# Two routed-expert layers with gated linear attention between them

A Trainium2 kernel in raw Bass, and a series of changes to it. Each change is traced through the code, then its result is given.

SP loads the token tiles into `rows`. The Vector engine and ScalarE normalise them, and the Pool's indirect DMAs in `sort_rows` write each row to its expert's slot in `slots_in`, which SP has filled beforehand from `fill`. An expert pass runs over 46 slot tiles per layer: SP loads a 24-place `ring`, the PE transposes and multiplies through PSUM banks, ScalarE and the Vector engine apply bias and relu, and the Pool scatters results by token id to `x1` or `out`. Between the two expert passes, eight attention steps run over the reloaded rows. Counting semaphores order all of this, among them `ids_ready`, `rows_sorted`, `xT_copied` and `xnT_ready`.

## The inputs

The reference program's inputs, by name, type and shape:

~~~text
L0_attn_x: float32 [4, 1024, 128]
L0_attn_Wq: float32 [128, 128]
L0_attn_Wk: float32 [128, 128]
L0_attn_Wv: float32 [128, 128]
L0_attn_Wo: float32 [128, 128]
L0_attn_gamma: float32 [128]
L0_attn_beta: float32 [128]
L0_attn_Wg1: float32 [128, 8]
L0_attn_Wg2: float32 [8, 128]
L0_ffn_Wr: float32 [8, 128]
L0_ffn_br: float32 [8]
L0_ffn_W1: float32 [8, 512, 128]
L0_ffn_b1: float32 [8, 512]
L0_ffn_W2: float32 [8, 128, 512]
L0_ffn_b2: float32 [8, 128]
~~~

## The kernel

This version passes the check below. Parts that the changes do not touch are left out, as marked.

~~~python
from collections import namedtuple
from contextlib import ExitStack
import numpy as np
import concourse.bass as bass
from concourse import mybir
F32 = mybir.dt.float32
BF16 = mybir.dt.bfloat16
I32 = mybir.dt.int32
ALU = mybir.AluOpType
ACT = mybir.ActivationFunctionType
AX_X = mybir.AxisListType.X
P = 128
BATCH, SEQ, D = 4, 1024, 128
STEPS = SEQ // P
TOKEN_TILES = BATCH * STEPS
EXPERTS, FF = 8, 512
FB = FF // P
GROUPS = 2
GROUP_STEPS = STEPS // GROUPS
GROUP_TILES = TOKEN_TILES // GROUPS
SLOT_TILES = GROUP_TILES + EXPERTS - 1
LAYER_TILES = GROUPS * SLOT_TILES
LAYERS = 2
UNITS = LAYERS * GROUPS
NO_TOKEN = BATCH * SEQ
HEADS = 16
HD = D // HEADS
PAIRS = HEADS // 2
UH = HD * HD
UW = HEADS * UH
EPS = 1e-5
ROW = 272
ID_AT = 2 * D
RING = 24
W1_BUFS = 4
LOAD_SEMS = 8
SCATTER_SEMS = 12
ROUND = 1.5 * 2.0 ** 23
RSQRT_MAGIC = float(0x5F3759DF + 0x00800000)
ROOT_3_8 = float(np.sqrt(3 / 8))
CONST = {}
_at = 0
for _name, _width in (("ident", P), ("carry_mask", P), ("decay_q", P), ("decay_k", P), ("decay_c", 1),
                      ("upper", P), ("ones", P), ("not_first", EXPERTS * GROUP_TILES),
# ... lines 45 to 47 left out
CONST_W = _at
Step = namedtuple("Step", "n par")
BIAS_W = FF + D
def step(k):
    return Step(k, k % 2)
def wait(eng, sem, value):
    if value > 0:
        eng.wait_ge(sem, value)
class Chain:
    def __init__(self, eng, sem):
        self.eng, self.sem, self.k = eng, sem, 0
# ... lines 59 to 62 left out
def build(nc, x, w1t, bias, w2t, wrt, br, wqkv, wg1t, wg2, wo, gamma, beta, decay, const, out):
    with ExitStack() as ctx:
        def sb(name, shape, dt=F32):
            return ctx.enter_context(nc.sbuf_tensor(name, shape, dt))
        def pb(name, shape=(P, 512)):
            return ctx.enter_context(nc.psum_tensor(name, list(shape), F32))
        def sem(name):
            return ctx.enter_context(nc.semaphore(name))
        slots_in = [nc.dram_tensor(f"slots_in{u}", (SLOT_TILES * P, ROW), F32, kind="Internal").ap() for u in range(UNITS)]
        x1 = nc.dram_tensor("x1", (BATCH * SEQ, D), F32, kind="Internal").ap()
        rows = sb("rows", [P, TOKEN_TILES * ROW])
        ring = sb("ring", [P, RING * ROW])
        w1_ring = [sb(f"w1_ring{i}", [P, FF]) for i in range(W1_BUFS)]
        w2_sb = sb("w2_sb", [P, EXPERTS * FF])
        b1_rows = sb("b1_rows", [EXPERTS, FF])
        b1_t = sb("b1_t", [P, EXPERTS * FB])
        b2_sb = sb("b2_sb", [P, EXPERTS * D])
        b1_cur = [sb(f"b1_cur{i}", [P, FB]) for i in range(2)]
        slot_xT = [sb(f"slot_xT{i}", [P, P]) for i in range(2)]
# ... lines 82 to 128 left out
        AHEAD, OUTPUT, ROUTED = 0, BATCH, 2 * BATCH
        LN_W = max(3 * BATCH, GROUP_TILES)
# ... lines 131 to 135 left out
        def cst(name, rows_=P):
            a, w = CONST[name]
            return const_sb[0:rows_, a:a + w]
        ident = cst("ident")
        onehot = cst("upper")
        per_batch = lambda ap, w=D: ap.rearrange("p (b d) -> p b d", b=BATCH)
        rows_v = rows[:, :].rearrange("p (t w) -> p t w", w=ROW)
        row_of = lambda t: rows[:, t * ROW:(t + 1) * ROW]
        x_of = lambda t: rows[:, t * ROW:t * ROW + D]
        n_of = lambda t: rows[:, t * ROW + D:t * ROW + 2 * D]
        x_of_step = lambda s: rows_v[:, s * BATCH:(s + 1) * BATCH, 0:D]
        in_ring = lambda G, lo=0, hi=ROW: ring[:, G % RING * ROW + lo:G % RING * ROW + hi]
        ids_in_ring = lambda G: in_ring(G, ID_AT, ID_AT + 1).bitcast(I32)
        x_loaded = [sem(f"x_loaded{c}") for c in range(STEPS)]
        const_loaded, decay_loaded = sem("const_loaded"), sem("decay_loaded")
        router_loaded, attn_w_loaded = sem("router_loaded"), sem("attn_w_loaded")
# ... lines 152 to 158 left out
        logits_added0 = [sem(f"logits_added0_{g}") for g in range(GROUPS)]
        ln_chain0 = [sem(f"ln_chain0_{g}") for g in range(GROUPS)]
        route_chain, onehot_ready, counts_ready, counts_read, slots_known, owners_known = (
            by_unit("route_chain"), by_unit("onehot_ready"), by_unit("counts_ready"), by_unit("counts_read"),
            by_unit("slots_known"), by_unit("owners_known"))
        rows_sorted = by_unit("rows_sorted")
        slot_loaded = [sem(f"slot_loaded{r}") for r in range(LOAD_SEMS)]
        scattered = [sem(f"scattered{r}") for r in range(SCATTER_SEMS)]
        w1_loaded = [sem(f"w1_loaded{r}") for r in range(W1_BUFS)]
        xT_ready, xT_copied, b1_copied = sem("xT_ready"), sem("xT_copied"), sem("b1_copied")
        up_a, up_b, relu_a, relu_b = sem("up_a"), sem("up_b"), sem("relu_a"), sem("relu_b")
        down_done, biased, y_done = sem("down_done"), sem("biased"), sem("y_done")
        ln_chain, ln_ready, xn_done, xnT_ready, xnT_copied = (
            sem("ln_chain"), sem("ln_ready"), sem("xn_done"), sem("xnT_ready"), sem("xnT_copied"))
        qkv_ready, qkv_done, gate_ready, gate_done = sem("qkv_ready"), sem("qkv_done"), sem("gate_ready"), sem("gate_done")
        outer_done, kd_done, qT_ready, qdT_done = sem("outer_done"), sem("kd_done"), sem("qT_ready"), sem("qdT_done")
# ... lines 175 to 177 left out
        on_done, onT_ready, onT_copied, gated, wo_ready, res_done = (
            sem("on_done"), sem("onT_ready"), sem("onT_copied"), sem("gated"),
            sem("wo_ready"), sem("res_done"))
        b2_halved, carry_aged = sem("b2_halved"), sem("carry_aged")
        delta_masked = sem("delta_masked")
        first_outer_done, table_loaded = sem("first_outer_done"), sem("table_loaded")
        WARM0, WARM1 = 3, 4
        TURNS = range(-1, STEPS)
        ln_turn = lambda k: max(k + 1, 0)
        EARLY_SCATTERS = 6
        ROUTE_TURN = GROUP_STEPS - 1 + 3
        xT_bank, bank_a, bank_b, y_bank = bank[0], bank[1], bank[2], bank[6]
        counts_bank = bank[5]
        router_bank = [bank[4], bank[7]]
        SMALL = 11
        wait_scattered = lambda eng, G: eng.wait_ge(scattered[G % SCATTER_SEMS], 16 * (G // SCATTER_SEMS + 1))
        layer_of = lambda G: G // LAYER_TILES
        unit_of = lambda G: G // SLOT_TILES
# ... lines 196 to 207 left out
        def _(sp):
            by_step = lambda ap: ap.rearrange("(b c p) d -> p c b d", b=BATCH, p=P)
            x_v, x1_v = by_step(x), by_step(x1)
            for c in range(STEPS):
                sp.dma_start(x_of_step(c), x_v[:, c]).then_inc(x_loaded[c], 16)
            def fill_slots(u):
                sp.dma_start(slots_in[u].rearrange("(p t) w -> p t w", p=P),
                             fill[:, :].unsqueeze(1).to_broadcast([P, SLOT_TILES, ROW])).then_inc(slots_filled[u], 16)
            sp.wait_ge(fill_ready, 3)
            fill_slots(0)
            fill_slots(1)
            def load_slot(G):
                u = unit_of(G)
                if first_of_unit(G):
                    sp.wait_ge(rows_sorted[u], 16 * GROUP_TILES)
                if G >= RING:
                    wait_scattered(sp, G - RING)
                at = (G - u * SLOT_TILES) * P
                sp.dma_start(in_ring(G), slots_in[u][at:at + P, :]).then_inc(slot_loaded[G % LOAD_SEMS], 16)
            def load_w1(G):
                if first_of_unit(G):
                    sp.wait_ge(owners_known[unit_of(G)], 1)
                k = G % LAYER_TILES
                e = sp.value_load(owner_ff[0:1, k:k + 1], min_val=0, max_val=(EXPERTS - 1) * FF)
                wait(sp, up_b, G - W1_BUFS + 1)
                sp.dma_start(w1_ring[G % W1_BUFS][:, :], w1t[:, bass.ds(e, FF)]).then_inc(w1_loaded[G % W1_BUFS], 16)
            def load_x1(c):
                sp.dma_start(x_of_step(c), x1_v[:, c]).then_inc(x_loaded[c], 16)
            SLOTS_AHEAD, W1_AHEAD, X1_AT = 6, 3, 32
            def loads(first, end, hooks):
                for G in range(first - SLOTS_AHEAD, end):
                    if G in hooks:
                        hooks[G]()
                    if G + SLOTS_AHEAD < end:
                        load_slot(G + SLOTS_AHEAD)
                    if first <= G + W1_AHEAD < end:
                        load_w1(G + W1_AHEAD)
            def first_group_back():
                for G in range(SLOT_TILES):
                    wait_scattered(sp, G)
                for c in range(GROUP_STEPS):
                    load_x1(c)
            loads(0, LAYER_TILES, {X1_AT: first_group_back})
            for G in range(SLOT_TILES, LAYER_TILES):
                wait_scattered(sp, G)
            for c in range(GROUP_STEPS, STEPS):
                load_x1(c)
            fill_slots(2)
            fill_slots(3)
            loads(LAYER_TILES, LAYERS * LAYER_TILES, {})
            for G in range(LAYERS * LAYER_TILES - SCATTER_SEMS, LAYERS * LAYER_TILES):
                wait_scattered(sp, G)
        @block.gpsimd
        def _(pool):
            pool.memset(fill[:, 0:ID_AT], 0.0).then_inc(fill_ready, 1)
            pool.memset(fill[:, ID_AT + 1:ROW], 0.0).then_inc(fill_ready, 1)
            pool.memset(fill[:, ID_AT:ID_AT + 1].bitcast(I32), NO_TOKEN).then_inc(fill_ready, 1)
            pool.memset(rows_v[:, :, ID_AT + 1:ROW], 0.0).then_inc(ids_ready, 1)
            pool.memset(carry[:, :], 0.0).then_inc(carry_done, 1)
            def sort_rows(u):
                pool.wait_ge(rows_kept, (u + 1) * GROUP_STEPS)
                pool.wait_ge(ids_ready, 2)
                pool.wait_ge(slots_known[u], 1)
                pool.wait_ge(slots_filled[u], 16)
                for t in range(GROUP_TILES):
                    pool.indirect_dma_start(
                        slots_in[u], bass.IndirectOffsetOnAxis(ap=slot_of[u][:, t:t + 1], axis=0),
                        row_of(u % GROUPS * GROUP_TILES + t), None).then_inc(rows_sorted[u], 16)
            def scatter(first, end):
                for G in range(first, end):
                    pool.wait_ge(y_done, G + 1)
                    if G >= SCATTER_SEMS:
                        wait_scattered(pool, G - SCATTER_SEMS)
                    pool.indirect_dma_start(
                        x1 if layer_of(G) == 0 else out, bass.IndirectOffsetOnAxis(ap=ids_in_ring(G), axis=0),
                        in_ring(G, 0, D), None, bounds_check=NO_TOKEN - 1,
                        oob_is_err=False).then_inc(scattered[G % SCATTER_SEMS], 16)
            def decay_keys(n):
                pool.wait_ge(qkv_done, BATCH * (n + 1))
                wait(pool, delta_ready, n - 1)
                pool.tensor_tensor(per_batch(kd[n % 2][:, :]),
                                   qkv[n % 2][:, :].rearrange("p (b w) -> p b w", b=BATCH)[:, :, D:2 * D],
                                   cst("decay_k").unsqueeze(1).to_broadcast([P, BATCH, D]), ALU.mult).then_inc(kd_done, 1)
            def update_carry(n):
                pool.wait_ge(delta_copied, n + 1)
                pool.tensor_tensor(per_batch(carry_new[:, :]), per_batch(carry_new[:, :]),
                                   cst("carry_mask").unsqueeze(1).to_broadcast([P, BATCH, D]),
                                   ALU.mult).then_inc(delta_masked, 1)
                pool.wait_ge(delta_masked, n + 1)
                pool.wait_ge(carry_aged, n + 1)
                pool.tensor_tensor(carry[:, :], carry[:, :], carry_new[:, :], ALU.add).then_inc(carry_done, 1)
            def outer_products(n):
                pool.wait_ge(qkv_done, BATCH * (n + 1))
                wait(pool, state_ready, PAIRS * (n - 1))
                for h in range(2):
                    if n > 0 or h > 0:
                        for b in range(BATCH):
                            last = outer_product(pool, n, h, b)
                        last.then_inc(outer_done, 1)
            sort_rows(0)
            sort_rows(1)
            scatter(0, LAYER_TILES)
            for n in range(STEPS):
                outer_products(n)
                if n + 1 < STEPS:
                    decay_keys(n)
                if n > 0:
                    update_carry(n - 1)
            sort_rows(2)
            scatter(LAYER_TILES, LAYER_TILES + EARLY_SCATTERS)
            sort_rows(3)
            scatter(LAYER_TILES + EARLY_SCATTERS, LAYERS * LAYER_TILES)
        @block.scalar
        def _(act):
            act.dma_start(const_sb[:, :], const).then_inc(const_loaded, 16)
            act.dma_start(wr_sb[:, :], wrt).then_inc(router_loaded, 16)
            act.dma_start(br_sb[:, :], br.partition_broadcast(P)).then_inc(router_loaded, 16)
# ... lines 325 to 336 left out
            act.dma_start(decay_sb[:, :], decay).then_inc(decay_loaded, 16)
            def normalise(dst, src, par, col, done):
                for b in range(BATCH):
                    nc.scalar.activation(dst[:, b * D:(b + 1) * D], src(b), ACT.Identity,
# ... lines 341 to 346 left out
            def expert_pass(l, between):
                base, end = l * LAYER_TILES, (l + 1) * LAYER_TILES
                def copy_xT(G):
                    act.wait_ge(xT_ready, G + 1)
                    wait(act, up_b, G - 1)
                    nc.scalar.activation(slot_xT[G % 2][:, :], xT_bank[:, 0:P], ACT.Copy).then_inc(xT_copied, 1)
                def copy_b1(G):
                    if first_of_unit(G):
                        act.wait_ge(owners_known[unit_of(G)], 1)
                    e = act.value_load(owner_fb[0:1, G - base:G - base + 1], min_val=0, max_val=(EXPERTS - 1) * FB)
                    wait(act, relu_b, G - 1)
                    wait(act, relu_a, G - 1)
                    nc.scalar.activation(b1_cur[G % 2][:, :], b1_t[:, bass.ds(e, FB)], ACT.Copy).then_inc(b1_copied, 1)
                def relu_first(G):
                    act.wait_ge(up_a, G + 1)
                    act.wait_ge(b1_copied, G + 1)
                    wait(act, down_done, G - 1)
                    for f in range(2):
                        last = nc.scalar.activation(hT_a[G % 2][:, f * P:(f + 1) * P], bank_a[:, f * P:(f + 1) * P], ACT.Relu,
                                                    bias=b1_cur[G % 2][:, f:f + 1])
                    last.then_inc(relu_a, 1)
                for G in range(base - 1, end):
                    if G - base in between:
                        between[G - base]()
                    if G + 1 < end:
                        copy_b1(G + 1)
                        copy_xT(G + 1)
                    if G >= base:
                        relu_first(G)
            def attn_front(s):
                act.wait_ge(xnT_ready, s.n + 1)
                wait(act, gate_ready, s.n - 1)
                nc.scalar.activation(xnT[s.par][:, :], bank[5][:, :], ACT.Copy).then_inc(xnT_copied, 1)
                if s.n >= 2:
                    age_carry(s.n - 2)
# ... lines 382 to 404 left out
            def normalise_routed(k):
                act.wait_ge(ln_ready, ln_turn(k) + 1)
                for b in range(BATCH):
                    t, col = (k - 2) * BATCH + b, ROUTED + b
                    last = nc.scalar.activation(n_of(t), x_of(t), ACT.Identity,
                                                bias=shift[k % 2][:, col:col + 1], scale=rstd[k % 2][:, col:col + 1])
                last.then_inc(rows_kept, 1)
            def age_carry(k):
                act.wait_ge(delta_ready, k + 1)
                act.wait_ge(carry_done, k + 1)
                act.wait_ge(inter_ready, k + 1)
                nc.scalar.activation(carry[:, :], carry[:, :], ACT.Copy, scale=cst("decay_c")).then_inc(carry_aged, 1)
                nc.scalar.activation(carry_new[:, :], bank[6][:, :], ACT.Copy).then_inc(delta_copied, 1)
            def normalise_ahead(n, par, col):
                wait(act, xnT_ready, n)
                normalise(xn, lambda b: x_of(n * BATCH + b), par, col, xn_done)
            def first_ahead(n):
                act.wait_ge(ln_ready, 1)
                normalise_ahead(n, 0, n * BATCH)
            def attention(k):
                if k + 1 < STEPS:
                    attn_front(step(k + 1))
                else:
                    age_carry(k - 1)
                if 0 <= k - 3:
                    route_copy(STEPS + k - 3, step(k - 3).par, bank[4])
                if k >= 0:
                    gate_tanh(step(k))
                    act.wait_ge(ln_ready, ln_turn(k) + 1)
                if 0 <= k - 1:
                    normalise_output(k)
                if 0 <= k - 1:
                    output_copy(k)
                if 0 <= k and k + 2 < STEPS:
                    normalise_ahead(k + 2, k % 2, AHEAD)
                if 0 <= k - 2:
                    normalise_routed(k)
            def normalise_step(r):
                for b in range(BATCH):
                    t, col = r * BATCH + b, (r - GROUP_STEPS) * BATCH + b
                    last = nc.scalar.activation(n_of(t), x_of(t), ACT.Identity, bias=shift[1][:, col:col + 1],
                                                scale=rstd[1][:, col:col + 1])
                last.then_inc(rows_kept, 1)
            act.wait_ge(table_loaded, 1)
            for r in range(GROUP_STEPS):
                route_copy(r, r % 2, bank[r % 2])
            act.wait_ge(ln_chain0[1], SMALL + 2)
            act.wait_ge(rows_kept, GROUP_STEPS)
            normalise_step(GROUP_STEPS)
            for r in range(GROUP_STEPS, STEPS):
# ... lines 455 to 457 left out
            act.wait_ge(wg_ready, 1)
            nc.scalar.activation(wg_sb[:, :], bank[7][:, 0:D], ACT.Copy)
            nc.scalar.activation(b1_t[:, :].rearrange("p (e f) -> p f e", f=FB),
                                 bank[7][:, D:D + EXPERTS * FB].rearrange("p (f e) -> p f e", f=FB),
                                 ACT.Copy).then_inc(wg_copied, 1)
            act.wait_ge(wg_copied, 1)
            expert_pass(0, {41: lambda: first_ahead(0), 44: lambda: first_ahead(1)})
            act.wait_ge(attn_w_loaded, 16 * 6)
            for k in TURNS:
                attention(k)
            expert_pass(1, {
                1: lambda: route_copy(STEPS + 5, 1, bank[4]), 2: lambda: normalise_output(8),
                3: lambda: output_copy(8), 4: lambda: normalise_routed(8),
# ... lines 471 to 473 left out
        def _(dve):
            def tile_stats(col, src, tiles=BATCH):
                for b in range(tiles):
                    last = nc.vector.bn_stats(st[:, col + b, :], src(b))
                return last
            def small(i, lo, hi, par, chain, base, ready):
                c = slice(lo, hi)
                stt = nc.vector.scalar_tensor_tensor
                dve.wait_ge(chain, base + i + 1)
                if i == 0:
                    nc.vector.tensor_tensor(mean2[:, c], st[:, c, 1], st[:, c, 4], ALU.add)
                    stt(out=var[:, c], in0=st[:, c, 2], scalar=D * EPS, in1=st[:, c, 5], op0=ALU.add, op1=ALU.add)
                    ins = nc.vector.tensor_tensor(tt[:, c], st[:, c, 1], st[:, c, 4], ALU.subtract)
                elif i == 1:
                    ins = nc.vector.tensor_tensor(uu[:, c], tt[:, c], tt[:, c], ALU.mult)
                elif i == 2:
                    ins = stt(out=var[:, c], in0=var[:, c], scalar=4.0 / D, in1=uu[:, c], op0=ALU.mult, op1=ALU.add)
                elif i == 3:
                    ins = nc.vector.tensor_scalar(yy[:, c].bitcast(I32), var[:, c].bitcast(I32), -0.5, RSQRT_MAGIC,
                                                  ALU.mult, ALU.add)
                elif i in (4, 7):
                    ins = nc.vector.tensor_tensor(tt[:, c], yy[:, c], yy[:, c], ALU.mult)
                elif i == 5:
                    ins = stt(out=uu[:, c], in0=tt[:, c], scalar=-0.5 / 4, in1=var[:, c], op0=ALU.mult, op1=ALU.mult)
                elif i == 6:
                    ins = stt(out=yy[:, c], in0=uu[:, c], scalar=1.5, in1=yy[:, c], op0=ALU.add, op1=ALU.mult)
                elif i == 8:
                    ins = stt(out=uu[:, c], in0=tt[:, c], scalar=ROOT_3_8 / 4, in1=var[:, c], op0=ALU.mult, op1=ALU.mult)
                elif i == 9:
                    ins = stt(out=tt[:, c], in0=uu[:, c], scalar=-10 / 8 / ROOT_3_8, in1=uu[:, c], op0=ALU.add, op1=ALU.mult)
                elif i == 10:
                    ins = stt(out=rstd[par][:, c], in0=tt[:, c], scalar=15 / 8, in1=yy[:, c], op0=ALU.add, op1=ALU.mult)
                else:
                    stt(out=shift[par][:, c], in0=mean2[:, c], scalar=-0.5, in1=rstd[par][:, c],
                        op0=ALU.mult, op1=ALU.mult).then_inc(ready, 1)
                    return
                ins.then_inc(chain, 1)
            def route_stats(g):
                for c in range(GROUP_STEPS):
                    r = g * GROUP_STEPS + c
                    dve.wait_ge(x_loaded[r], 16)
                    last = tile_stats(c * BATCH, lambda b: x_of(r * BATCH + b))
                last.then_inc(ln_chain0[g], 1)
                for i in range(SMALL + 1):
                    small(i, 0, GROUP_TILES, g, ln_chain0[g], 0, ln_chain0[g])
            def normalise_first_group():
                dve.wait_ge(ln_chain0[0], SMALL + 2)
                for t in range(GROUP_TILES):
                    ins = nc.vector.tensor_scalar(n_of(t), x_of(t), rstd[0][:, t:t + 1],
                                                  shift[0][:, t:t + 1], ALU.mult, ALU.add)
                    if t % BATCH == BATCH - 1:
                        ins.then_inc(rows_kept, 1)
            def add_router_bias(at, src, tiles, added):
                n = tiles * EXPERTS
                nc.vector.tensor_tensor(
                    logits[:, bass.ds(at, n)].rearrange("p (b e) -> p b e", e=EXPERTS),
                    src[:, 0:n].rearrange("p (b e) -> p b e", e=EXPERTS),
                    br_sb[:, :].unsqueeze(1).to_broadcast([P, tiles, EXPERTS]), ALU.add).then_inc(added, 1)
            chains = [Chain(dve, route_chain[u]) for u in range(UNITS)]
            n_counts = GROUP_TILES * EXPERTS
# ... lines 534 to 574 left out
            def route_owners(u):
# ... lines 576 to 584 left out
                nc.vector.tensor_scalar(owner_fb[:, part], owner_f[:, :], float(FB), None, ALU.mult)
                nc.vector.tensor_scalar(owner_ff[:, part], owner_f[:, :], float(FF), None, ALU.mult).then_inc(owners_known[u], 1)
            def route(u):
                for part in (route_choose, route_read_counts, route_count, route_place, route_owners):
                    part(u)
            def expert_pass(l, between):
                base, end = l * LAYER_TILES, (l + 1) * LAYER_TILES
                def add_b2(G):
                    if first_of_unit(G):
                        dve.wait_ge(owners_known[unit_of(G)], 1)
                    e = dve.value_load(owner_d[0:1, G - base:G - base + 1], min_val=0, max_val=(EXPERTS - 1) * D)
                    dve.wait_ge(slot_loaded[G % LOAD_SEMS], 16 * (G // LOAD_SEMS + 1))
                    nc.vector.tensor_tensor(in_ring(G, 0, D), in_ring(G, 0, D), b2_sb[:, bass.ds(e, D)], ALU.add).then_inc(biased, 1)
                def relu_second(G):
                    dve.wait_ge(up_b, G + 1)
                    dve.wait_ge(b1_copied, G + 1)
                    wait(dve, down_done, G - 1)
                    for f in range(2):
                        last = nc.vector.tensor_scalar(hT_b[G % 2][:, f * P:(f + 1) * P], bank_b[:, f * P:(f + 1) * P],
                                                       b1_cur[G % 2][:, 2 + f:3 + f], 0.0, ALU.add, ALU.max)
                    last.then_inc(relu_b, 1)
                def add_y(G):
                    dve.wait_ge(down_done, G + 1)
                    dve.wait_ge(biased, G + 1)
                    nc.vector.scalar_tensor_tensor(out=in_ring(G, 0, D), in0=y_bank[:, 0:D], scalar=0.5, in1=in_ring(G, 0, D),
                                                   op0=ALU.mult, op1=ALU.add).then_inc(y_done, 1)
                for G in range(base - 1, end + 1):
                    if G - base in between:
                        between[G - base]()
                    if G + 1 < end:
                        add_b2(G + 1)
                    if base <= G < end:
                        relu_second(G)
                    if G > base:
                        add_y(G - 1)
            def front(s):
                dve.wait_ge(qT_ready, s.n + 1)
                wait(dve, inter_ready, s.n - 1)
                nc.vector.tensor_tensor(per_batch(qdT[s.par][:, :]), per_batch(bank[5][:, :]),
                                        cst("decay_q").unsqueeze(1).to_broadcast([P, BATCH, P]),
                                        ALU.mult).then_inc(qdT_done, 1)
            def times_q(s, h):
                q_ = qkv[s.par][:, :].rearrange("p (b w) -> p b w", b=BATCH)
# ... lines 628 to 630 left out
                nc.vector.tensor_tensor(qS[h % 3][:, :].rearrange("p (b a e) -> p b a e", b=BATCH, e=HD),
                                        bank[h % 3][:, :].rearrange("p (b a e) -> p b a e", b=BATCH, e=HD),
                                        q2, ALU.mult).then_inc(qS_done, 1)
            def sum_d(s, h):
                dve.wait_ge(qS_done, PAIRS * s.n + h + 1)
                w = BATCH * 2 * HD
                nc.vector.tensor_reduce(o_in[:, h * w:(h + 1) * w].rearrange("p (a e) -> p a e", e=HD),
                                        qS[h % 3][:, :].rearrange("p (a d e) -> p a e d", d=HD, e=HD),
                                        AX_X, ALU.add).then_inc(o_in_done, 1)
            def join(s):
                dve.wait_ge(inter_ready, s.n + 1)
# ... lines 642 to 644 left out
                nc.vector.tensor_tensor(
                    o_all[:, :].rearrange("p (b h w) -> p b h w", b=BATCH, w=w2),
                    bank[7][:, :].rearrange("p (b h w) -> p b h w", b=BATCH, w=w2),
                    o_in[:, :].rearrange("p (h b w) -> p b h w", b=BATCH, w=w2), ALU.add).then_inc(o_done, 1)
            def gate(s):
                dve.wait_ge(onT_copied, s.n + 1)
                dve.wait_ge(gate_done, s.n + 1)
                wait(dve, wo_ready, s.n)
                nc.vector.scalar_tensor_tensor(out=o_gT[:, :], in0=gateT[s.par][:, :], scalar=1.0, in1=o_nT[:, :],
                                               op0=ALU.add, op1=ALU.mult).then_inc(gated, 1)
            def residual(s):
                dve.wait_ge(wo_ready, s.n + 1)
                nc.vector.scalar_tensor_tensor(out=x_of_step(s.n), in0=per_batch(bank[7][:, :]), scalar=0.5, in1=x_of_step(s.n),
                                               op0=ALU.mult, op1=ALU.add).then_inc(res_done, 1)
            res_tile = lambda s: lambda b: x_of(s * BATCH + b)
            def first_stats():
# ... lines 661 to 663 left out
                last.then_inc(ln_chain, 1)
            def turn_small(k, first, end, lo, hi):
                for i in range(first, end):
                    small(i, lo, hi, k % 2, ln_chain, ln_turn(k) * (SMALL + 1), ln_ready)
            def output_stats(k):
                dve.wait_ge(o_done, k)
                return tile_stats(OUTPUT, lambda b: o_all[:, b * D:(b + 1) * D])
# ... lines 671 to 674 left out
            def router_bias(s):
                dve.wait_ge(logits_ready, STEPS + s + 1)
                add_router_bias(s * BATCH * EXPERTS, bank[4], BATCH, logits_added)
# ... lines 678 to 682 left out
            def attention(k):
                here = step(k)
                if k >= 0:
                    cols = []
                    if k + 2 < STEPS:
                        dve.wait_ge(x_loaded[k + 2], 32)
                        last = tile_stats(AHEAD, res_tile(k + 2))
                        cols.append(AHEAD)
                    if 0 <= k - 1:
                        last = output_stats(k)
                        cols.append(OUTPUT)
                    times_q(here, 0)
                    if 0 <= k - 2:
                        residual_stats(k)
                        cols.append(ROUTED)
                    else:
                        last.then_inc(ln_chain, 1)
                    lo, hi = min(cols), max(cols) + BATCH
                    for h in range(PAIRS):
                        turn_small(k, 2 * h, min(2 * h + 1, SMALL + 1), lo, hi)
                        if h + 1 < PAIRS:
                            times_q(here, h + 1)
                        turn_small(k, 2 * h + 1, min(2 * h + 2, SMALL + 1), lo, hi)
                        sum_d(here, h)
                if k == -1:
                    first_outer()
                if k + 1 < STEPS:
                    front(step(k + 1))
                if 0 <= k:
                    join(here)
                if 0 <= k - 1:
                    gate(step(k - 1))
                if 0 <= k - 3:
                    router_bias(k - 3)
            dve.wait_ge(const_loaded, 16)
            nc.vector.tensor_copy(upper_bf[:, :], cst("upper"))
            nc.vector.tensor_copy(ones_bf[:, :], cst("ones")).then_inc(bf_ready, 1)
            nc.vector.tensor_copy(rows_v[:, :, ID_AT].bitcast(I32), cst("token")).then_inc(ids_ready, 1)
            dve.wait_ge(router_loaded, 32)
            route_stats(0)
# ... lines 723 to 728 left out
            dve.wait_ge(b2_loaded, 16)
            nc.vector.tensor_scalar(b2_sb[:, :], b2_sb[:, :], 0.5, None, ALU.mult).then_inc(b2_halved, 1)
            dve.wait_ge(b2_halved, 1)
            chain_at = lambda first, end: lambda: turn_small(-2, first, end, 0, 2 * BATCH)
# ... lines 733 to 744 left out
                13: lambda: route_place(3), 14: lambda: route_owners(3)})
        @block.tensor
        def _(pe):
            mm = nc.tensor.matmul
            def keep_warm(count):
                for _ in range(count):
                    for r in range(0, P, 32):
                        mm(bank[r // 32][:, :], ident[r:r + 32, :], const_sb[r:r + 32, 0:512], start=True, stop=True)
            def keep_warm_by_columns(count):
                for i in range(count):
                    for c in range(0, P, 32):
                        mm(bank[3][c:c + 32, 0:P], ident[:, 0:32], const_sb[:, 0:P], start=True, stop=True)
            def transpose4(dst, src, done):
                for b in range(BATCH):
                    last = nc.tensor.transpose(dst[:, b * P:(b + 1) * P], src(b), ident)
                last.then_inc(done, 1)
            def route_product(r, par, dst, at):
                pe.wait_ge(rnT_copied, r + 1)
                for b in range(BATCH):
                    last = mm(dst[:, at + b * EXPERTS:at + (b + 1) * EXPERTS], rnT[par][:, b * P:(b + 1) * P], wr_sb[:, :],
                              start=True, stop=True)
                last.then_inc(logits_ready, 1)
            def route_counts(u):
                pe.wait_ge(onehot_ready[u], 1)
                n = GROUP_TILES * EXPERTS
                mm(counts_bank[:, 0:n], upper_bf[:, :], onehot_bf[:, :], start=True, stop=True)
                mm(counts_bank[:, n:2 * n], ones_bf[:, :], onehot_bf[:, :], start=True, stop=True).then_inc(counts_ready[u], 1)
            def expert_pass(l, between):
                base, end = l * LAYER_TILES, (l + 1) * LAYER_TILES
                expert = {}
                def look_up(G):
                    if first_of_unit(G):
                        pe.wait_ge(owners_known[unit_of(G)], 1)
                    expert[G] = pe.value_load(owner_ff[0:1, G - base:G - base + 1], min_val=0, max_val=(EXPERTS - 1) * FF)
                def transpose_x(G):
                    pe.wait_ge(slot_loaded[G % LOAD_SEMS], 16 * (G // LOAD_SEMS + 1))
                    wait(pe, xT_copied, G)
                    nc.tensor.transpose(xT_bank[:, 0:P], in_ring(G, D, 2 * D), ident).then_inc(xT_ready, 1)
                def up(G):
                    pe.wait_ge(xT_copied, G + 1)
                    pe.wait_ge(w1_loaded[G % W1_BUFS], 16 * (G // W1_BUFS + 1))
                    for half, (to, before, done) in enumerate(((bank_a, relu_a, up_a), (bank_b, relu_b, up_b))):
                        wait(pe, before, G)
                        for f in range(2):
                            last = mm(to[:, f * P:(f + 1) * P], w1_ring[G % W1_BUFS][:, (2 * half + f) * P:(2 * half + f + 1) * P],
                                      slot_xT[G % 2][:, :], start=True, stop=True)
                        last.then_inc(done, 1)
                def down(G):
                    pe.wait_ge(relu_a, G + 1)
                    pe.wait_ge(relu_b, G + 1)
                    wait(pe, y_done, G)
                    for f in range(FB):
                        h = (hT_a, hT_b)[f // 2][G % 2]
                        last = mm(y_bank[:, 0:D], h[:, f % 2 * P:(f % 2 + 1) * P], w2_sb[:, bass.ds(expert[G] + f * D, D)],
                                  start=(f == 0), stop=(f == FB - 1))
                    last.then_inc(down_done, 1)
                for G in range(base - 1, end + 1):
                    if G + 1 < end:
                        transpose_x(G + 1)
                    if base <= G < end:
                        up(G)
                        look_up(G)
                    if G > base:
                        down(G - 1)
                    if G - base in between:
                        between[G - base]()
            def norm_transpose(s):
                pe.wait_ge(xn_done, BATCH * (s.n + 1))
                wait(pe, qdT_done, s.n)
                transpose4(bank[5], lambda b: xn[:, b * D:(b + 1) * D], xnT_ready)
            def project(s, b):
# ... lines 816 to 821 left out
                mm(bank[3 + b % 2][:, 0:3 * D], xnT[s.par][:, b * P:(b + 1) * P], wqkv_sb[:, :],
                   start=True, stop=True).then_inc(qkv_ready, 1)
            def gate_product(s):
                if s.n == 0:
                    pe.wait_ge(y_done, LAYER_TILES)
                wait(pe, delta_copied, s.n)
                mm(bank[6][:, :], wg_sb[:, :], xnT[s.par][:, :], start=True, stop=True).then_inc(gate_ready, 1)
            def state_product(s, h):
                if s.n == 0 and h == 0:
# ... lines 831 to 862 left out
            def out_product(s):
                pe.wait_ge(gated, s.n + 1)
                pe.wait_ge(o_done, min(s.n + 2, STEPS))
                for b in range(BATCH):
                    last = mm(bank[7][:, b * D:(b + 1) * D], o_gT[:, b * P:(b + 1) * P], wo_sb[:, :], start=True, stop=True)
                last.then_inc(wo_ready, 1)
            def route_transpose(s):
                pe.wait_ge(rows_kept, STEPS + s.n + 1)
                wait(pe, logits_added, s.n)
                transpose4(bank[4], lambda b: n_of(s.n * BATCH + b), rnT_ready)
            def attention(k):
                cur, nxt = step(k), step(k + 1)
                has_cur, has_nxt = 0 <= k < STEPS, 0 <= k + 1 < STEPS
                for h in range(PAIRS):
                    if has_cur:
                        state_product(cur, h)
                    if h == 0 and 0 <= k - 2 < STEPS:
                        out_product(step(k - 2))
                    if has_nxt:
                        if h == 0 and k >= 0:
                            norm_transpose(nxt)
                        if 1 <= h <= BATCH:
                            project(nxt, h - 1)
                        if h == BATCH + 2:
                            q_transpose(nxt)
                    if has_cur and h == BATCH + 1:
                        gate_product(cur)
                    if 0 <= k - 3 and h == BATCH + 2:
                        route_transpose(step(k - 3))
                if has_cur:
                    inter_product(cur)
                    if k + 1 < STEPS:
                        carry_product(cur)
                if 0 <= k - 1 < STEPS:
                    out_transpose(step(k - 1))
                if 0 <= k - 3:
                    s = step(k - 3)
                    route_product(STEPS + s.n, s.par, bank[4], 0)
            pe.wait_ge(const_loaded, 16)
            keep_warm(WARM0)
            keep_warm_by_columns(WARM1)
            pe.wait_ge(router_loaded, 32)
            for g in range(GROUPS):
                for k in range(GROUP_STEPS + 1):
                    r = g * GROUP_STEPS + k
                    if k < GROUP_STEPS:
                        pe.wait_ge(rows_kept, r + 1)
                        wait(pe, rnT_copied, r - 1)
                        transpose4(bank[r % 2], lambda b: n_of(r * BATCH + b), rnT_ready)
# ... lines 912 to 922 left out
                last = nc.tensor.transpose(bank[7][:, D + f * EXPERTS:D + (f + 1) * EXPERTS], b1_rows[:, f * P:(f + 1) * P],
                                           ident[0:EXPERTS, 0:EXPERTS])
            last.then_inc(wg_ready, 1)
            pe.wait_ge(wg_copied, 1)
            pe.wait_ge(w2_loaded, 16)
            pe.wait_ge(rows_sorted[0], 16 * GROUP_TILES)
            keep_warm_by_columns(WARM1)
            expert_pass(0, {42: lambda: norm_transpose(step(0))})
            pe.wait_ge(decay_loaded, 16)
            for k in TURNS:
                attention(k)
                if k == ROUTE_TURN:
                    pe.wait_ge(qdT_done, k + 2)
                    route_counts(2)
# ... lines 937 to 950 left out
def constants():
# ... lines 952 to 956 left out
    parts = {
# ... lines 958 to 964 left out
        "not_first": np.tile((np.arange(EXPERTS * GROUP_TILES) % GROUP_TILES != 0)[None, :], (P, 1)),
        "prefer": np.tile((EXPERTS - np.arange(EXPERTS))[None, :], (P, 1)),
        "token": i[:, None] + P * (np.arange(STEPS)[:, None] + STEPS * np.arange(BATCH)[None, :]).reshape(1, -1),
        "slot_tile": np.tile(np.arange(SLOT_TILES)[None, :], (P, 1)),
# ... lines 969 to 971 left out
def kernel(**inputs):
# ... lines 973 to 995 left out
    args = [nc.dram_tensor(k, v.shape, mybir.dt.from_np(v.dtype), kind="ExternalInput").ap() for k, v in arrays.items()]
    out = nc.dram_tensor("out_x", (BATCH * SEQ, D), F32, kind="ExternalOutput").ap()
# ... lines 998 to 1001 left out
~~~

## The check

Each version is built for the chip and then run in the instruction-level simulator with its race detector on. The run must end, and the outputs must be finite and agree with the reference within bounds. A version can fail by a data race (a PSUM bank conflict among them), a semaphore race, a deadlock, NaN or inf, wrong values, a read of memory that it has not written, or a refusal by the build. The simulator fills memory that was never written with NaN and refuses most reads of bytes that still belong to an earlier tile.

## Change 1, to the kernel above

~~~diff
--- before.py
+++ after.py
@@ -35,6 +35,7 @@
 W1_BUFS = 4
 LOAD_SEMS = 8
 SCATTER_SEMS = 12
+IN_FLIGHT = 2
 ROUND = 1.5 * 2.0 ** 23
 RSQRT_MAGIC = float(0x5F3759DF + 0x00800000)
 ROOT_3_8 = float(np.sqrt(3 / 8))
@@ -270,14 +271,16 @@
                 pool.wait_ge(slots_known[u], 1)
                 pool.wait_ge(slots_filled[u], 16)
                 for t in range(GROUP_TILES):
+                    if u % GROUPS == 1 and t > 1:
+                        pool.wait_ge(rows_sorted[u], 16 * (t - 1))
                     pool.indirect_dma_start(
                         slots_in[u], bass.IndirectOffsetOnAxis(ap=slot_of[u][:, t:t + 1], axis=0),
                         row_of(u % GROUPS * GROUP_TILES + t), None).then_inc(rows_sorted[u], 16)
             def scatter(first, end):
                 for G in range(first, end):
                     pool.wait_ge(y_done, G + 1)
-                    if G >= SCATTER_SEMS:
-                        wait_scattered(pool, G - SCATTER_SEMS)
+                    if G >= IN_FLIGHT:
+                        wait_scattered(pool, G - IN_FLIGHT)
                     pool.indirect_dma_start(
                         x1 if layer_of(G) == 0 else out, bass.IndirectOffsetOnAxis(ap=ids_in_ring(G), axis=0),
                         in_ring(G, 0, D), None, bounds_check=NO_TOKEN - 1,
~~~

The Pool now waits on `rows_sorted[u]` between the indirect DMAs of odd units, and `scatter` waits for the scatter `IN_FLIGHT` tiles back instead of `SCATTER_SEMS`. Two things are to be checked: whether `rows_sorted[u]` at `16 * (t - 1)` denotes a definite set of finished DMAs, and whether each `scattered` semaphore's previous scatter is known complete before the semaphore is reused.

In unit 1 the DMAs for `t` = 0 and `t` = 1 are issued with no wait between them, and both increment `rows_sorted[1]` by 16. Before `t` = 2 the Pool waits for `16 * (t - 1)` = 16. The Trainium skill's "DMA: Bandwidth & Descriptors" says that a DMA's increments arrive one by one from engines that finish independently, and that two DMAs in flight on one semaphore can fill each other's count. With up to 32 increments outstanding, 16 may be the first DMA, the second, or a mixture. The wait stands for no definite set of finished DMAs.

In `scatter`, tile G waits for tile G - 2. The previous user of `scattered[G % SCATTER_SEMS]` is tile G - 12, and the Pool waited for it before issuing tile G - 10. Each of the 12 semaphores has at most one unfinished scatter, so this place holds.

The ambiguous wait guards no buffer. SP still asks for the full 256, so on a chip an early pass would only put more DMAs in flight. The check nevertheless counts the ambiguous wait as a semaphore race.

Verdict: it fails with a semaphore race.

Result: the version failed with a semaphore race.

~~~text
SemaphoreRace: Pool (I-1562) waits for semaphore $158 rows_sorted1 >= 16, which can be met by Pool (I-1556) (incremented it to 16) and also by Pool (I-1559) (incremented it to 32): on hardware the wait may pass after either.
~~~

## Change 2, to the kernel above

~~~diff
--- before.py
+++ after.py
@@ -748,12 +748,7 @@
             mm = nc.tensor.matmul
             def keep_warm(count):
                 for _ in range(count):
-                    for r in range(0, P, 32):
-                        mm(bank[r // 32][:, :], ident[r:r + 32, :], const_sb[r:r + 32, 0:512], start=True, stop=True)
-            def keep_warm_by_columns(count):
-                for i in range(count):
-                    for c in range(0, P, 32):
-                        mm(bank[3][c:c + 32, 0:P], ident[:, 0:32], const_sb[:, 0:P], start=True, stop=True)
+                    mm(bank[3][:, :], ident, const_sb[:, 0:512], start=True, stop=True)
             def transpose4(dst, src, done):
                 for b in range(BATCH):
                     last = nc.tensor.transpose(dst[:, b * P:(b + 1) * P], src(b), ident)
@@ -900,7 +895,6 @@
                     route_product(STEPS + s.n, s.par, bank[4], 0)
             pe.wait_ge(const_loaded, 16)
             keep_warm(WARM0)
-            keep_warm_by_columns(WARM1)
             pe.wait_ge(router_loaded, 32)
             for g in range(GROUPS):
                 for k in range(GROUP_STEPS + 1):
@@ -926,7 +920,7 @@
             pe.wait_ge(wg_copied, 1)
             pe.wait_ge(w2_loaded, 16)
             pe.wait_ge(rows_sorted[0], 16 * GROUP_TILES)
-            keep_warm_by_columns(WARM1)
+            keep_warm(WARM1)
             expert_pass(0, {42: lambda: norm_transpose(step(0))})
             pe.wait_ge(decay_loaded, 16)
             for k in TURNS:
~~~

`keep_warm` now issues one full-array matmul per count into all of `bank[3]`, and `keep_warm_by_columns` is removed, with its second call becoming `keep_warm(WARM1)`. Two things are to be checked: whether all 512 columns of `bank[3]` hold nothing still to be read at each call, and whether `ident` and `const_sb[:, 0:512]` are fully loaded before the first matmul.

The first call directly follows `pe.wait_ge(const_loaded, 16)`, at the head of the PE's program, so its 3 matmuls find no earlier result in `bank[3]`. Between the calls, routing transposes go to `bank[r % 2]`, router products belong to `bank[4]` and `bank[7]`, counts to `bank[5]`, and the `wg_sb` copy reads `bank[7]`. The second call adds 4 matmuls, and `expert_pass(0)` works in banks 0, 1, 2 and 6, and through its hook in `bank[5]`. `bank[3]` next gets a result in `project`, with `start=True` over columns `0:3 * D`, and `qkv_ready` is incremented by that matmul. The Trainium skill's "TensorE: Matmul & The Clock Gate" says that matmuls complete in program order, so that result lands last. Banks 0 and 1 lose their warm-up writes, but `transpose4` fills 4 * 128 = 512 columns of each before `route_copy` reads.

`ident` and `const_sb[:, 0:512]` both lie in `const_sb`, which one DMA loads whole with `.then_inc(const_loaded, 16)`. The PE's wait takes the full 16, so both operands have landed. The output is 512 fp32 columns, exactly one 2 KiB bank, so both places hold.

Verdict: it passes the check.

Result: the version passed the check.

## Change 3, to the kernel above

~~~diff
--- before.py
+++ after.py
@@ -29,8 +29,8 @@
 UH = HD * HD
 UW = HEADS * UH
 EPS = 1e-5
-ROW = 272
-ID_AT = 2 * D
+ROW = 144
+ID_AT, SCALE_AT, SHIFT_AT = D, D + 1, D + 2
 RING = 24
 W1_BUFS = 4
 LOAD_SEMS = 8
@@ -71,7 +71,9 @@
         slots_in = [nc.dram_tensor(f"slots_in{u}", (SLOT_TILES * P, ROW), F32, kind="Internal").ap() for u in range(UNITS)]
         x1 = nc.dram_tensor("x1", (BATCH * SEQ, D), F32, kind="Internal").ap()
         rows = sb("rows", [P, TOKEN_TILES * ROW])
+        normed = sb("normed", [P, TOKEN_TILES * D])
         ring = sb("ring", [P, RING * ROW])
+        slot_n = [sb(f"slot_n{i}", [P, D]) for i in range(3)]
         w1_ring = [sb(f"w1_ring{i}", [P, FF]) for i in range(W1_BUFS)]
         w2_sb = sb("w2_sb", [P, EXPERTS * FF])
         b1_rows = sb("b1_rows", [EXPERTS, FF])
@@ -142,7 +144,7 @@
         rows_v = rows[:, :].rearrange("p (t w) -> p t w", w=ROW)
         row_of = lambda t: rows[:, t * ROW:(t + 1) * ROW]
         x_of = lambda t: rows[:, t * ROW:t * ROW + D]
-        n_of = lambda t: rows[:, t * ROW + D:t * ROW + 2 * D]
+        n_of = lambda t: normed[:, t * D:(t + 1) * D]
         x_of_step = lambda s: rows_v[:, s * BATCH:(s + 1) * BATCH, 0:D]
         in_ring = lambda G, lo=0, hi=ROW: ring[:, G % RING * ROW + lo:G % RING * ROW + hi]
         ids_in_ring = lambda G: in_ring(G, ID_AT, ID_AT + 1).bitcast(I32)
@@ -165,7 +167,7 @@
         slot_loaded = [sem(f"slot_loaded{r}") for r in range(LOAD_SEMS)]
         scattered = [sem(f"scattered{r}") for r in range(SCATTER_SEMS)]
         w1_loaded = [sem(f"w1_loaded{r}") for r in range(W1_BUFS)]
-        xT_ready, xT_copied, b1_copied = sem("xT_ready"), sem("xT_copied"), sem("b1_copied")
+        xT_ready, xT_copied, b1_copied, slot_normed = sem("xT_ready"), sem("xT_copied"), sem("b1_copied"), sem("slot_normed")
         up_a, up_b, relu_a, relu_b = sem("up_a"), sem("up_b"), sem("relu_a"), sem("relu_b")
         down_done, biased, y_done = sem("down_done"), sem("biased"), sem("y_done")
         ln_chain, ln_ready, xn_done, xnT_ready, xnT_copied = (
@@ -262,11 +264,11 @@
             pool.memset(fill[:, 0:ID_AT], 0.0).then_inc(fill_ready, 1)
             pool.memset(fill[:, ID_AT + 1:ROW], 0.0).then_inc(fill_ready, 1)
             pool.memset(fill[:, ID_AT:ID_AT + 1].bitcast(I32), NO_TOKEN).then_inc(fill_ready, 1)
-            pool.memset(rows_v[:, :, ID_AT + 1:ROW], 0.0).then_inc(ids_ready, 1)
+            pool.memset(rows_v[:, :, SHIFT_AT + 1:ROW], 0.0).then_inc(ids_ready, 1)
             pool.memset(carry[:, :], 0.0).then_inc(carry_done, 1)
             def sort_rows(u):
                 pool.wait_ge(rows_kept, (u + 1) * GROUP_STEPS)
-                pool.wait_ge(ids_ready, 2)
+                pool.wait_ge(ids_ready, 2 + 2 * min(u + 1, GROUPS))
                 pool.wait_ge(slots_known[u], 1)
                 pool.wait_ge(slots_filled[u], 16)
                 for t in range(GROUP_TILES):
@@ -408,7 +410,9 @@
                     t, col = (k - 2) * BATCH + b, ROUTED + b
                     last = nc.scalar.activation(n_of(t), x_of(t), ACT.Identity,
                                                 bias=shift[k % 2][:, col:col + 1], scale=rstd[k % 2][:, col:col + 1])
-                last.then_inc(rows_kept, 1)
+                tiles, cols = slice((k - 2) * BATCH, (k - 1) * BATCH), slice(ROUTED, ROUTED + BATCH)
+                nc.scalar.activation(rows_v[:, tiles, SCALE_AT], rstd[k % 2][:, cols], ACT.Copy)
+                nc.scalar.activation(rows_v[:, tiles, SHIFT_AT], shift[k % 2][:, cols], ACT.Copy).then_inc(rows_kept, 1)
             def age_carry(k):
                 act.wait_ge(delta_ready, k + 1)
                 act.wait_ge(carry_done, k + 1)
@@ -516,6 +520,10 @@
                 last.then_inc(ln_chain0[g], 1)
                 for i in range(SMALL + 1):
                     small(i, 0, GROUP_TILES, g, ln_chain0[g], 0, ln_chain0[g])
+                dve.wait_ge(ln_chain0[g], SMALL + 2)
+                tiles = slice(g * GROUP_TILES, (g + 1) * GROUP_TILES)
+                nc.vector.tensor_copy(rows_v[:, tiles, SCALE_AT], rstd[g][:, 0:GROUP_TILES]).then_inc(ids_ready, 1)
+                nc.vector.tensor_copy(rows_v[:, tiles, SHIFT_AT], shift[g][:, 0:GROUP_TILES]).then_inc(ids_ready, 1)
             def normalise_first_group():
                 dve.wait_ge(ln_chain0[0], SMALL + 2)
                 for t in range(GROUP_TILES):
@@ -589,11 +597,16 @@
                     part(u)
             def expert_pass(l, between):
                 base, end = l * LAYER_TILES, (l + 1) * LAYER_TILES
+                def normalise_slot(G):
+                    dve.wait_ge(slot_loaded[G % LOAD_SEMS], 16 * (G // LOAD_SEMS + 1))
+                    wait(dve, xT_ready, G - 2)
+                    nc.vector.tensor_scalar(slot_n[G % 3][:, :], in_ring(G, 0, D), in_ring(G, SCALE_AT, SCALE_AT + 1),
+                                            in_ring(G, SHIFT_AT, SHIFT_AT + 1), ALU.mult, ALU.add).then_inc(slot_normed, 1)
                 def add_b2(G):
                     if first_of_unit(G):
                         dve.wait_ge(owners_known[unit_of(G)], 1)
                     e = dve.value_load(owner_d[0:1, G - base:G - base + 1], min_val=0, max_val=(EXPERTS - 1) * D)
-                    dve.wait_ge(slot_loaded[G % LOAD_SEMS], 16 * (G // LOAD_SEMS + 1))
+                    dve.wait_ge(slot_normed, G + 1)
                     nc.vector.tensor_tensor(in_ring(G, 0, D), in_ring(G, 0, D), b2_sb[:, bass.ds(e, D)], ALU.add).then_inc(biased, 1)
                 def relu_second(G):
                     dve.wait_ge(up_b, G + 1)
@@ -608,7 +621,10 @@
                     dve.wait_ge(biased, G + 1)
                     nc.vector.scalar_tensor_tensor(out=in_ring(G, 0, D), in0=y_bank[:, 0:D], scalar=0.5, in1=in_ring(G, 0, D),
                                                    op0=ALU.mult, op1=ALU.add).then_inc(y_done, 1)
+                normalise_slot(base)
                 for G in range(base - 1, end + 1):
+                    if G + 2 < end:
+                        normalise_slot(G + 2)
                     if G - base in between:
                         between[G - base]()
                     if G + 1 < end:
@@ -777,9 +793,9 @@
                         pe.wait_ge(owners_known[unit_of(G)], 1)
                     expert[G] = pe.value_load(owner_ff[0:1, G - base:G - base + 1], min_val=0, max_val=(EXPERTS - 1) * FF)
                 def transpose_x(G):
-                    pe.wait_ge(slot_loaded[G % LOAD_SEMS], 16 * (G // LOAD_SEMS + 1))
+                    pe.wait_ge(slot_normed, G + 1)
                     wait(pe, xT_copied, G)
-                    nc.tensor.transpose(xT_bank[:, 0:P], in_ring(G, D, 2 * D), ident).then_inc(xT_ready, 1)
+                    nc.tensor.transpose(xT_bank[:, 0:P], slot_n[G % 3][:, :], ident).then_inc(xT_ready, 1)
                 def up(G):
                     pe.wait_ge(xT_copied, G + 1)
                     pe.wait_ge(w1_loaded[G % W1_BUFS], 16 * (G // W1_BUFS + 1))
~~~

Slot rows shrink to 144 columns carrying `x`, the token id, scale and shift, and the Vector engine normalises each loaded slot into `slot_n`. Two things are to be checked: whether the `ids_ready` thresholds in `sort_rows` cover every column the DMAs read, and whether `slot_normed` and `xT_ready` order each read of a ring slot and of `slot_n` before its overwrite.

Each indirect DMA reads 144 columns: `x`, the id at 128, scale at 129, shift at 130, and padding 131 to 143 from the Pool's memset. `ids_ready` gets 1 from that memset, 1 from the `token` copy, 2 from `route_stats(0)` and 2 from `route_stats(1)`, 6 in all. `sort_rows(0)` waits for 4. The memset and the first three Vector increments make 4, but so do `token`, scale and shift of group 0 and scale of group 1, without the memset. `route_stats(1)` needs `x_loaded[4]` to `x_loaded[7]`, which SP loads before any wait, so it can run ahead of the Pool. The threshold names no definite set. At 6, the later calls are definite.

`normalise_slot(G)` waits for `xT_ready` at G - 2, so transpose G - 3, the last reader of `slot_n[G % 3]`, is done. `add_b2(G)` and `transpose_x(G)` wait for `slot_normed` at G + 1. This place holds.

Only padding is unguarded, and the expert pass uses columns 0 to 130, so a chip's outputs would not suffer. The check still finds a semaphore race at 4.

Verdict: it fails with a semaphore race.

Result: the version failed with a semaphore race.

~~~text
SemaphoreRace: Pool (I-1501) waits for semaphore $116 ids_ready >= 4, which can be met by Pool (I-1496) (incremented it to 1) and also by DVE (I-5037) (incremented it to 5), DVE (I-5038) (incremented it to 6): on hardware the wait may pass after either.
~~~

## Change 4, to the kernel above

~~~diff
--- before.py
+++ after.py
@@ -35,6 +35,7 @@
 W1_BUFS = 4
 LOAD_SEMS = 8
 SCATTER_SEMS = 12
+IN_FLIGHT = 2
 ROUND = 1.5 * 2.0 ** 23
 RSQRT_MAGIC = float(0x5F3759DF + 0x00800000)
 ROOT_3_8 = float(np.sqrt(3 / 8))
@@ -162,6 +163,7 @@
             by_unit("route_chain"), by_unit("onehot_ready"), by_unit("counts_ready"), by_unit("counts_read"),
             by_unit("slots_known"), by_unit("owners_known"))
         rows_sorted = by_unit("rows_sorted")
+        odd_rows_sorted = {u: sem(f"odd_rows_sorted{u}") for u in range(UNITS) if u % GROUPS == 1}
         slot_loaded = [sem(f"slot_loaded{r}") for r in range(LOAD_SEMS)]
         scattered = [sem(f"scattered{r}") for r in range(SCATTER_SEMS)]
         w1_loaded = [sem(f"w1_loaded{r}") for r in range(W1_BUFS)]
@@ -219,7 +221,11 @@
             def load_slot(G):
                 u = unit_of(G)
                 if first_of_unit(G):
-                    sp.wait_ge(rows_sorted[u], 16 * GROUP_TILES)
+                    if u % GROUPS == 1:
+                        sp.wait_ge(rows_sorted[u], 16 * GROUP_TILES // 2)
+                        sp.wait_ge(odd_rows_sorted[u], 16 * GROUP_TILES // 2)
+                    else:
+                        sp.wait_ge(rows_sorted[u], 16 * GROUP_TILES)
                 if G >= RING:
                     wait_scattered(sp, G - RING)
                 at = (G - u * SLOT_TILES) * P
@@ -270,9 +276,12 @@
                 pool.wait_ge(slots_known[u], 1)
                 pool.wait_ge(slots_filled[u], 16)
                 for t in range(GROUP_TILES):
+                    done = odd_rows_sorted[u] if u % GROUPS == 1 and t % 2 == 1 else rows_sorted[u]
+                    if u % GROUPS == 1:
+                        wait(pool, done, 16 * (t // 2))
                     pool.indirect_dma_start(
                         slots_in[u], bass.IndirectOffsetOnAxis(ap=slot_of[u][:, t:t + 1], axis=0),
-                        row_of(u % GROUPS * GROUP_TILES + t), None).then_inc(rows_sorted[u], 16)
+                        row_of(u % GROUPS * GROUP_TILES + t), None).then_inc(done, 16)
             def scatter(first, end):
                 for G in range(first, end):
                     pool.wait_ge(y_done, G + 1)
~~~

In odd units, `sort_rows` alternates its indirect DMAs between `rows_sorted[u]` and the new `odd_rows_sorted[u]`, waiting on each before reuse, and `load_slot` waits on both. Two things are to be checked: whether each of the two semaphores has at most one unfinished DMA at every wait, and whether every waiter on an odd unit's rows asks for totals that the split semaphores reach.

In units 1 and 3 the eight DMAs with even `t` increment `rows_sorted[u]` and the eight with odd `t` increment `odd_rows_sorted[u]`. Before each, the Pool waits on that same semaphore for `16 * (t // 2)`. At `t` = 0 and 1 this is 0 and `wait` issues nothing. At `t` = 2 it asks `rows_sorted[u]` for 16 when only DMA 0 has been issued on it, and at `t` = 3 it asks the other for 16 when only DMA 1 has. In general t // 2 DMAs have been issued on the semaphore, all but the last were already awaited, and the threshold is their full total. One unfinished DMA at most stands behind each wait. The DMA engines finish without further Pool work, so the waits end.

SP's `load_slot` for an odd unit asks each semaphore for `16 * GROUP_TILES // 2` = 128, and 8 DMAs of 16 give exactly that. Even units still put 16 * 16 = 256 on `rows_sorted[u]`, which `load_slot` and the PE's `pe.wait_ge(rows_sorted[0], 16 * GROUP_TILES)` await. `IN_FLIGHT` enters no printed wait, and `scatter` keeps `SCATTER_SEMS`. Every total is reached and definite.

Verdict: it passes the check.

Result: the version passed the check.
